# A change to a kernel

A Trainium2 kernel in Tile. Each change is traced through the code before it is run; then its result is given, and at the end why.

## The inputs

The reference program's inputs, by name, type and shape:

~~~text
L0_attn_x: float32 [1, 2048, 512]
L0_attn_Wq: float32 [2048, 512]
L0_attn_Wk: float32 [512, 512]
L0_attn_Wv: float32 [512, 512]
L0_attn_Wo: float32 [512, 2048]
L0_ffn_w_cls: float32 [64, 512]
L0_ffn_bias: float32 [64]
L0_ffn_w_gate_up: float32 [32, 512, 512]
L0_ffn_w_down: float32 [32, 256, 512]
~~~

## The kernel

This version passes the check below.

~~~python
from contextlib import ExitStack
import concourse.bass as bass
import concourse.tile as tile
from concourse import mybir
from concourse.bass import ts
from concourse.masks import make_identity
from concourse._compat import with_exitstack
F32 = mybir.dt.float32
I32 = mybir.dt.int32
BF16 = mybir.dt.bfloat16
AF = mybir.ActivationFunctionType
ALU = mybir.AluOpType
AX = mybir.AxisListType
PSUM = bass.MemoryType.PSUM
DRAM = bass.MemoryType.DRAM
P = 128
S = 2048
D = 512
H = 16
G = 4
R = H // G
HD = 128
SB = 512
NSB = S // SB
NC = SB // P
KD = D // P
E = 32
EZ = 64
TOPK = 8
CAP = 256
Q = 4
NQ = E // Q
SL = P // Q
C2 = SL + P
NCOL = NQ + 2 * E
FI = 256
NU = 10
AHEAD_W = 5
SCALE = 1.5
BIG = 16384.0
NONE = 4096
LISTED = S // P - 2
NS = P * NCOL
XW = D + E
XR = S + P
@with_exitstack
def linattn_moe(
    ctx: ExitStack,
    tc: tile.TileContext,
    x: bass.AP,
    wqT: bass.AP,
    wkT: bass.AP,
    wvT: bass.AP,
    woT: bass.AP,
    wcT: bass.AP,
    bias: bass.AP,
    wgu: bass.AP,
    wdn: bass.AP,
    cosT: bass.AP,
    sinT: bass.AP,
    out: bass.AP,
):
    nc = tc.nc
    dram = ctx.enter_context(tc.tile_pool(name="dram", bufs=1, space=DRAM))
    const = ctx.enter_context(tc.tile_pool(name="const", bufs=1))
    rows = dram.tile([XR, XW], F32, name="rows")
    acc = dram.tile([XR, D], F32, name="acc")
    slots = [dram.tile([NS, 1], I32, name=f"slots{k}") for k in range(TOPK)]
    recip = [[dram.tile([R, SL, P], F32, name=f"recip_{sb}_{g}") for g in range(G)] for sb in range(NSB)]
    ident = const.tile([P, P], F32, name="ident")
    make_identity(nc, ident)
    causal = const.tile([P, P], F32, name="causal")
    nc.gpsimd.memset(causal, 1.0)
    nc.gpsimd.affine_select(
        out=causal, in_=causal, compare_op=ALU.is_ge, fill=0.0, base=0,
        pattern=[[1, P]], channel_multiplier=-1,
    )
    before = const.tile([P, P], F32, name="before")
    nc.gpsimd.memset(before, 1.0)
    nc.gpsimd.affine_select(
        out=before, in_=before, compare_op=ALU.is_gt, fill=0.0, base=0,
        pattern=[[1, P]], channel_multiplier=-1,
    )
    ones = const.tile([P, P], F32, name="ones")
    nc.gpsimd.memset(ones, 1.0)
    pick = const.tile([P, NC, SL], F32, name="pick")
    nc.gpsimd.memset(pick, 0.0)
    for c in range(NC):
        nc.gpsimd.memset(pick[:, c, c : c + 1], 1.0)
    zend = const.tile([P, G], F32, name="zend")
    mhalf = const.tile([P, NC], F32, name="mhalf")
    nc.gpsimd.memset(mhalf, -0.5)
    off_e = const.tile([P, E], F32, name="off_e")
    nc.gpsimd.iota(off_e, pattern=[[-1, NQ], [-SL * NCOL, Q]], base=int(BIG), channel_multiplier=0,
                   allow_small_or_imprecise_dtypes=True)
    off_2 = const.tile([P, E], F32, name="off_2")
    nc.gpsimd.iota(off_2, pattern=[[1 - 2 * Q, NQ], [SL * NCOL - 2, Q]], base=SL * NCOL - NQ,
                   channel_multiplier=0, allow_small_or_imprecise_dtypes=True)
    places = const.tile([P, SL], F32, name="places")
    nc.gpsimd.iota(places, pattern=[[1, SL]], base=0, channel_multiplier=0,
                   allow_small_or_imprecise_dtypes=True)
    tok2 = const.tile([P, S // P, 2], BF16, name="tok2")
    nc.gpsimd.iota(tok2[:, :, 0], pattern=[[0, S // P]], base=0, channel_multiplier=1,
                   allow_small_or_imprecise_dtypes=True)
    nc.gpsimd.iota(tok2[:, :, 1], pattern=[[1, S // P]], base=-NONE // P, channel_multiplier=0,
                   allow_small_or_imprecise_dtypes=True)
    held = const.tile([P, NQ, 2], F32, name="held")
    nc.gpsimd.memset(held, 0.0)
    nobody_f = const.tile([P, NQ], F32, name="nobody_f")
    nc.gpsimd.iota(nobody_f, pattern=[[0, NQ]], base=S, channel_multiplier=1,
                   allow_small_or_imprecise_dtypes=True)
    bits = const.tile([P, E // 2], F32, name="bits")
    nc.gpsimd.memset(bits[:, 0:1], 1.0)
    for i in (1, 2, 4, 8):
        nc.gpsimd.tensor_scalar(bits[:, i : 2 * i], bits[:, :i], float(2 ** i), None, ALU.mult)
    mine = const.tile([P, Q], F32, name="mine")
    nc.gpsimd.memset(mine, 0.0)
    for j in range(Q):
        nc.gpsimd.memset(mine[ts(j, SL), j : j + 1], 1.0)
    tok = const.tile([P, S // P], I32, name="tok")
    nc.gpsimd.iota(tok, pattern=[[P, S // P]], base=0, channel_multiplier=1)
    nobody = const.tile([P, NCOL], I32, name="nobody")
    nc.gpsimd.iota(nobody, pattern=[[0, NCOL]], base=S, channel_multiplier=1)
    selcum = const.tile([P, E], F32, name="selcum")
    nc.gpsimd.memset(selcum, 0.0)
    bias_r = const.tile([P, EZ], F32, name="bias_r")
    wc = const.tile([P, KD, EZ], F32, name="wc")
    idx = const.tile([P, 2 * E], I32, name="idx")
    idx_8b = const.tile([P, TOPK, NQ], I32, name="idx_8b")
    idx_m_f = const.tile([P, NQ], F32, name="idx_m_f")
    ai_last = const.tile([P, TOPK], I32, name="ai_last")
    flags = const.tile([P, 4], I32, name="flags")
    slots_v = [t.rearrange("(p j) o -> p (j o)", p=P) for t in slots]
    units = ctx.enter_context(tc.tile_pool(name="units", bufs=NU))
    weights = {}
    more_units = []
    def load_pair(i):
        home = units if i % 5 < 3 else more_units[0]
        tag = "unit" if home is units else "more"
        for e in (2 * i, 2 * i + 1):
            gu = home.tile([P, KD, 2, FI // P, P], F32, tag=tag, name=f"gu_{e}")
            nc.sync.dma_start(out=gu.rearrange("p k a c f -> p k (a c f)"),
                              in_=wgu[e].rearrange("(k p) f -> p k f", p=P))
            weights[e] = gu
        dn = home.tile([P, 2, FI // P, D], F32, tag=tag, name=f"dn_{i}")
        for j in range(2):
            nc.sync.dma_start(out=dn[:, j], in_=wdn[2 * i + j].rearrange("(k p) f -> p k f", p=P))
            weights[2 * i + j] = weights[2 * i + j], dn[:, j]
    def list_further(ch, ai):
        for k in range(TOPK):
            nc.gpsimd.indirect_dma_start(
                out=slots[k][:, :],
                out_offset=bass.IndirectOffsetOnAxis(ap=ai[:, k : k + 1], axis=0),
                in_=tok[:, ch : ch + 1],
                in_offset=None,
                bounds_check=NS - 1,
                oob_is_err=False,
            )
    with ExitStack() as ph:
        wts = ph.enter_context(tc.tile_pool(name="wts", bufs=1))
        blk = ph.enter_context(tc.tile_pool(name="blk", bufs=2))
        xnp = ph.enter_context(tc.tile_pool(name="xnp", bufs=1))
        qkp = ph.enter_context(tc.tile_pool(name="qkp", bufs=2))
        zp = ph.enter_context(tc.tile_pool(name="zp", bufs=1))
        rdp = ph.enter_context(tc.tile_pool(name="rdp", bufs=NC))
        rowp = ph.enter_context(tc.tile_pool(name="rowp", bufs=NC))
        vap = ph.enter_context(tc.tile_pool(name="vap", bufs=NC))
        otp = ph.enter_context(tc.tile_pool(name="otp", bufs=G))
        stp = ph.enter_context(tc.tile_pool(name="stp", bufs=2))
        tmp = ph.enter_context(tc.tile_pool(name="tmp", bufs=2))
        sml = ph.enter_context(tc.tile_pool(name="sml", bufs=2))
        p_tr = ph.enter_context(tc.tile_pool(name="p_tr", bufs=2, space=PSUM))
        p_pj = ph.enter_context(tc.tile_pool(name="p_pj", bufs=2, space=PSUM))
        p_sc = ph.enter_context(tc.tile_pool(name="p_sc", bufs=1, space=PSUM))
        p_o = ph.enter_context(tc.tile_pool(name="p_o", bufs=2, space=PSUM))
        p_ms = ph.enter_context(tc.tile_pool(name="p_ms", bufs=1, space=PSUM))
        def load_row(ch, use):
            t = rowp.tile([P, D], F32, tag="row", name=f"x{use}_{ch}")
            nc.sync.dma_start(out=t, in_=x[ts(ch, P), :])
            return t
        def load_block(sb):
            xs = [load_row(sb * NC + c, "n") for c in range(NC)]
            if sb == 0:
                first_weights()
            cs = blk.tile([P, SB], F32, tag="cs", name=f"cs_{sb}")
            nc.sync.dma_start(out=cs, in_=cosT[:, ts(sb, SB)])
            sn = blk.tile([P, SB], F32, tag="sn", name=f"sn_{sb}")
            nc.sync.dma_start(out=sn, in_=sinT[:, ts(sb, SB)])
            return xs, cs, sn
        wk = units.tile([P, KD, G * HD], F32, tag="unit", name="wk")
        wv = units.tile([P, KD, G * HD], F32, tag="unit", name="wv")
        wq = [units.tile([P, KD, R * HD], F32, tag="unit", name=f"wq_{g}") for g in range(G)]
        wo = [units.tile([P, R, D], F32, tag="unit", name=f"wo_{g}") for g in range(G)]
        def first_weights():
            nc.sync.dma_start(out=wk, in_=wkT.rearrange("(k p) o -> p k o", p=P))
            nc.sync.dma_start(out=wq[0], in_=wqT[:, ts(0, R * HD)].rearrange("(k p) o -> p k o", p=P))
        blocks = {0: load_block(0)}
        nc.sync.dma_start(out=wv, in_=wvT.rearrange("(k p) o -> p k o", p=P))
        for g in range(1, G):
            nc.sync.dma_start(out=wq[g], in_=wqT[:, ts(g, R * HD)].rearrange("(k p) o -> p k o", p=P))
        for g in range(G):
            nc.sync.dma_start(out=wo[g], in_=woT[ts(g, R * HD), :].rearrange("(h p) o -> p h o", p=P))
        nc.sync.dma_start(out=wc, in_=wcT.rearrange("(k p) o -> p k o", p=P))
        nc.sync.dma_start(out=bias_r, in_=bias.to_broadcast([P, EZ]))
        def rstd_of(var, n, name):
            v = sml.tile([P, n], F32, tag=f"lnv{n}", name=f"lnv_{name}")
            nc.vector.tensor_scalar(v, var, 1e-5, None, ALU.add)
            r = sml.tile([P, n], F32, tag=f"lnr{n}", name=f"lnr_{name}")
            rstd_of.last = nc.gpsimd.tensor_tensor(r, v, mhalf[:, :n], ALU.pow)
            return r
        def norm_block(sb):
            xs, _, _ = blocks[sb]
            mv = sml.tile([P, NC, 2], F32, tag="mv4", name=f"mv_{sb}")
            for c in range(NC):
                st = sml.tile([P, 6], F32, tag="st", name=f"st_{sb}_{c}")
                nc.vector.bn_stats(st, xs[c])
                nc.vector.bn_aggr(mv[:, c, :], st)
            rstd = rstd_of(mv[:, :, 1], NC, f"{sb}")
            xT = xnp.tile([P, KD, SB], F32, tag="xT", name=f"xT_{sb}")
            for c in range(NC):
                xn = xs[c]
                nc.vector.tensor_scalar(
                    xn, xn, mv[:, c, 0:1], rstd[:, c : c + 1], ALU.subtract, ALU.mult
                )
                pt = p_tr.tile([P, KD, P], F32, tag="tr", name=f"pxt_{sb}_{c}")
                for k in range(KD):
                    nc.tensor.transpose(pt[:, k, :], xn[:, ts(k, P)], ident)
                nc.scalar.copy(xT[:, :, ts(c, P)], pt)
            return xT
        def values(sb, c, xT):
            pv = p_pj.tile([P, G, HD], F32, tag="pj", name=f"pv_{sb}_{c}")
            pvf = pv.rearrange("p g d -> p (g d)")
            for k in range(KD):
                nc.tensor.matmul(pvf, lhsT=xT[:, k, ts(c, P)], rhs=wv[:, k, :],
                                 start=(k == 0), stop=(k == KD - 1))
            va = vap.tile([P, G, HD], F32, tag="va", name=f"va_{sb}_{c}")
            nc.scalar.copy(va, pv)
            return va
        def rope_feature(dst, ps, sb, name):
            _, cs, sn = blocks[sb]
            b = tmp.tile([P, SB], F32, tag="rb", name=f"rb_{name}")
            hh = HD // 2
            nc.vector.tensor_tensor(dst, ps, cs, ALU.mult)
            nc.vector.tensor_tensor(b[:hh], ps[hh:], sn[hh:], ALU.mult)
            nc.vector.tensor_tensor(b[hh:], ps[:hh], sn[:hh], ALU.mult)
            nc.vector.tensor_tensor(dst, dst, b, ALU.add)
            nc.vector.tensor_scalar(b, dst, 0.0, None, ALU.min)
            nc.scalar.activation(b, b, AF.Exp)
            nc.vector.scalar_tensor_tensor(dst, dst, 0.0, b, ALU.max, ALU.add)
        def project(sb, g, xT):
            kT = qkp.tile([P, SB], F32, tag="kT", name=f"kT_{sb}_{g}")
            pk = p_pj.tile([P, SB], F32, tag="pj", name=f"pk_{sb}_{g}")
            for k in range(KD):
                nc.tensor.matmul(pk, lhsT=wk[:, k, ts(g, HD)], rhs=xT[:, k, :],
                                 start=(k == 0), stop=(k == KD - 1))
            rope_feature(kT, pk, sb, f"k{sb}_{g}")
            zT = zp.tile([P, SB], F32, tag="zT", name=f"zT_{sb}_{g}")
            nc.vector.tensor_tensor_scan(zT, ones[:, 0:1].to_broadcast([P, SB]), kT,
                                         zend[:, g : g + 1] if sb else 0.0, ALU.mult, ALU.add)
            if sb < NSB - 1:
                nc.scalar.copy(zend[:, g : g + 1], zT[:, SB - 1 :])
            qT = qkp.tile([P, R, SB], F32, tag="qT", name=f"qT_{sb}_{g}")
            for r in range(R):
                pq = p_pj.tile([P, SB], F32, tag="pj", name=f"pq_{sb}_{g}_{r}")
                for k in range(KD):
                    nc.tensor.matmul(pq, lhsT=wq[g][:, k, ts(r, HD)], rhs=xT[:, k, :],
                                     start=(k == 0), stop=(k == KD - 1))
                rope_feature(qT[:, r, :], pq, sb, f"q{sb}_{g}_{r}")
            pd = p_tr.tile([P, P], F32, tag="tr", name=f"pd_{sb}_{g}")
            for c in range(NC):
                cc = ts(c, P)
                qz = tmp.tile([P, R, P], F32, tag="qz", name=f"qz_{sb}_{g}_{c}")
                nc.vector.tensor_tensor(qz, qT[:, :, cc], zT[:, cc].unsqueeze(1).to_broadcast([P, R, P]),
                                        ALU.mult)
                for r in range(R):
                    nc.tensor.matmul(pd[ts(r, SL)], lhsT=pick[:, c, :], rhs=qz[:, r, :],
                                     start=(c == 0), stop=(c == NC - 1))
            rd = sml.tile([P, P], F32, tag="rd", name=f"rd_{sb}_{g}")
            nc.vector.tensor_scalar(rd, pd, 1e-6, None, ALU.add)
            nc.vector.reciprocal(rd, rd)
            nc.sync.dma_start(out=recip[sb][g].rearrange("r m t -> (r m) t"), in_=rd)
            rds = []
            for c in range(NC):
                t = rdp.tile([P, R, P], F32, tag="rds", name=f"rds_{sb}_{g}_{c}")
                nc.sync.dma_start(out=t, in_=recip[sb][g][:, c, :].unsqueeze(0).to_broadcast([P, R, P]))
                rds.append(t)
            return kT, qT, rds
        state = [None] * G
        def attend(sb, g, c, proj, va, oT):
            kT, qT, rds = proj
            n = f"{sb}_{g}_{c}"
            cc = ts(c, P)
            psc = p_sc.tile([P, R, P], F32, tag="sc", name=f"psc_{n}")
            nc.tensor.matmul(psc, lhsT=kT[:, cc], rhs=qT[:, :, cc], start=True, stop=True)
            at = tmp.tile([P, R, P], F32, tag="at", name=f"at_{n}")
            nc.vector.tensor_tensor(at, psc, causal.unsqueeze(1).to_broadcast([P, R, P]), ALU.mult)
            old = state[g]
            po = p_o.tile([P, R, P], F32, tag="o", name=f"po_{n}")
            if old is not None:
                nc.tensor.matmul(po, lhsT=old, rhs=qT[:, :, cc], start=True, stop=False)
            nc.tensor.matmul(po, lhsT=va[:, g, :], rhs=at, start=(old is None), stop=True)
            nc.vector.tensor_tensor(oT[:, :, cc], po, rds[c], ALU.mult)
            if sb < NSB - 1 or c < NC - 1:
                pk = p_tr.tile([P, HD], F32, tag="tr", name=f"pk_{n}")
                nc.tensor.transpose(pk, kT[:, cc], ident)
                kk = tmp.tile([P, HD], F32, tag="kk", name=f"kk_{n}")
                nc.scalar.copy(kk, pk)
                pst = p_ms.tile([P, HD], F32, tag="ms", name=f"pst_{n}")
                nc.tensor.matmul(pst, lhsT=kk, rhs=va[:, g, :], start=True, stop=True)
                new = stp.tile([P, HD], F32, tag=f"st{g}", name=f"state_{n}")
                if old is None:
                    nc.vector.tensor_copy(new, pst)
                else:
                    nc.vector.tensor_tensor(new, pst, old, ALU.add)
                state[g] = new
        def output(sb, c, oTs, between=None):
            ch = sb * NC + c
            x1 = load_row(ch, "1")
            px = p_pj.tile([P, D], F32, tag="pj", name=f"px_{ch}")
            for h in range(H):
                if between is not None and h == H // 2:
                    between()
                nc.tensor.matmul(px, lhsT=oTs[h // R][:, h % R, ts(c, P)], rhs=wo[h // R][:, h % R, :],
                                 start=(h == 0), stop=(h == H - 1))
            nc.vector.tensor_tensor(x1, px, x1, ALU.add)
            nc.scalar.dma_start(out=acc[ts(ch, P), :], in_=x1)
            st = sml.tile([P, 6], F32, tag="st", name=f"st2_{ch}")
            nc.vector.bn_stats(st, x1)
            mv = sml.tile([P, 2], F32, tag="mv", name=f"mv2_{ch}")
            nc.vector.bn_aggr(mv, st)
            rstd = rstd_of(mv[:, 1:2], 1, f"2_{ch}")
            xw = tmp.tile([P, XW], F32, tag="xw", name=f"xw_{ch}")
            nc.vector.tensor_scalar(xw[:, :D], x1, mv[:, 0:1], rstd, ALU.subtract, ALU.mult)
            return xw
        def route(ch, xw):
            pt = p_tr.tile([P, KD, P], F32, tag="tr", name=f"prt_{ch}")
            for k in range(KD):
                nc.tensor.transpose(pt[:, k, :], xw[:, ts(k, P)], ident)
            xrT = tmp.tile([P, KD, P], F32, tag="qz", name=f"xrT_{ch}")
            nc.scalar.copy(xrT, pt)
            pl = p_ms.tile([P, EZ], F32, tag="ms", name=f"pl_{ch}")
            for k in range(KD):
                nc.tensor.matmul(pl, lhsT=xrT[:, k, :], rhs=wc[:, k, :],
                                 start=(k == 0), stop=(k == KD - 1))
            nmx = sml.tile([P, 1], F32, tag="nmx", name=f"nmx_{ch}")
            nc.vector.tensor_reduce(nmx, pl, AX.X, ALU.max, negate=True)
            sc = sml.tile([P, EZ], F32, tag="scr", name=f"scr_{ch}")
            nc.scalar.activation(sc, pl, AF.Exp, bias=nmx)
            sm = sml.tile([P, 1], F32, tag="sm", name=f"sm_{ch}")
            nc.vector.tensor_reduce(sm, sc, AX.X, ALU.add)
            nc.vector.reciprocal(sm, sm)
            nc.vector.tensor_scalar(sc, sc, sm, None, ALU.mult)
            sb_ = sml.tile([P, EZ], F32, tag="sbias", name=f"sbias_{ch}")
            nc.vector.tensor_tensor(sb_, sc, bias_r, ALU.add)
            t8 = sml.tile([P, TOPK], F32, tag="t8", name=f"t8_{ch}")
            nc.vector.max(out=t8, in_=sb_)
            rest = sml.tile([P, EZ], F32, tag="rest", name=f"rest_{ch}")
            nc.vector.match_replace(out=rest, in_to_replace=t8, in_values=sb_, imm_value=-3.0e38)
            sel = sml.tile([P, EZ], F32, tag="sel", name=f"sel_{ch}")
            nc.vector.tensor_tensor(sel, sb_, rest, ALU.not_equal)
            nc.vector.tensor_tensor(sc, sc, sel, ALU.mult)
            ws = sml.tile([P, 1], F32, tag="ws", name=f"ws_{ch}")
            nc.vector.tensor_reduce(ws, sc, AX.X, ALU.add)
            nc.vector.tensor_scalar(ws, ws, 1e-20, None, ALU.add)
            nc.vector.reciprocal(ws, ws)
            nc.vector.tensor_scalar(sc, sc, ws, SCALE, ALU.mult, ALU.mult)
            wz = sml.tile([P, 1], F32, tag="wz", name=f"wz_{ch}")
            nc.vector.tensor_reduce(wz, sc[:, E:], AX.X, ALU.add)
            nc.vector.tensor_scalar(wz, wz, 1.0, None, ALU.add)
            nc.vector.tensor_scalar(xw[:, D:], sc[:, :E], wz, None, ALU.mult)
            nc.scalar.dma_start(out=rows[ts(ch, P), :], in_=xw)
            pp = p_ms.tile([P, E], F32, tag="ms", name=f"pp_{ch}")
            nc.tensor.matmul(pp, lhsT=before, rhs=sel[:, :E], start=True, stop=False)
            nc.tensor.matmul(pp, lhsT=ones, rhs=selcum, start=False, stop=True)
            nc.vector.tensor_tensor(selcum, selcum, sel[:, :E], ALU.add)
            pos = sml.tile([P, E], F32, tag="pos", name=f"pos_{ch}")
            nc.vector.tensor_copy(pos, pp)
            if ch >= LISTED:
                free = sml.tile([P, E], F32, tag="hi", name=f"free_{ch}")
                nc.vector.tensor_scalar(free, sel[:, :E], -float(NONE), float(NONE), ALU.mult, ALU.add)
                nc.vector.tensor_tensor(free, pos, free, ALU.add)
                here = tmp.tile([P, E, SL], BF16, tag="rb", name=f"here_{ch}")
                ph_ = p_ms.tile([P, NQ, 2], F32, tag="ms", name=f"ph_{ch}")
                for i in range(2):
                    es = slice(i * E // 2, (i + 1) * E // 2)
                    nc.vector.tensor_tensor(here[:, es],
                                            free[:, es].unsqueeze(2).to_broadcast([P, E // 2, SL]),
                                            places.unsqueeze(1).to_broadcast([P, E // 2, SL]), ALU.is_equal)
                    for q in range(i * NQ // 2, (i + 1) * NQ // 2):
                        nc.tensor.matmul(ph_[:, q, :],
                                         lhsT=here[:, Q * q : Q * (q + 1), :].rearrange("p e s -> p (e s)"),
                                         rhs=tok2[:, ch, :], start=True, stop=True)
                nc.vector.tensor_tensor(held, held, ph_, ALU.add)
            hi = sml.tile([P, E], F32, tag="hi", name=f"hi_{ch}")
            nc.vector.tensor_scalar(hi, pos, float(C2), float(P * NCOL - 1), ALU.is_ge, ALU.mult)
            mi = sml.tile([P, E], F32, tag="mi", name=f"mi_{ch}")
            nc.vector.scalar_tensor_tensor(mi, pos, float(SL), off_2, ALU.is_ge, ALU.mult)
            ad = sml.tile([P, E], F32, tag="ad", name=f"ad_{ch}")
            nc.vector.scalar_tensor_tensor(ad, pos, -float(NCOL), off_e, ALU.mult, ALU.add)
            nc.vector.tensor_tensor(hi, hi, mi, ALU.add)
            nc.vector.tensor_tensor(ad, ad, hi, ALU.add)
            ok = sml.tile([P, E], F32, tag="ok", name=f"ok_{ch}")
            nc.vector.scalar_tensor_tensor(ok, pos, float(CAP), sel[:, :E], ALU.is_lt, ALU.mult)
            nc.vector.tensor_tensor(ad, ad, ok, ALU.mult)
            a8 = sml.tile([P, TOPK], F32, tag="a8", name=f"a8_{ch}")
            nc.vector.max(out=a8, in_=ad)
            ai = ai_last
            if ch < S // P - 1:
                ai = sml.tile([P, TOPK], I32, tag="ai", name=f"ai_{ch}")
            nc.vector.tensor_scalar(ai, a8, -1.0, BIG, ALU.mult, ALU.add)
            return ch, ai
        def route_and_list(ch, xw):
            list_further(*route(ch, xw))
        xTs = {0: norm_block(0)}
        for t in slots_v:
            nc.gpsimd.dma_start(out=t, in_=nobody)
        zeros = tmp.tile([P, XW], F32, tag="xw", name="zeros")
        nc.gpsimd.memset(zeros, 0.0)
        nc.gpsimd.dma_start(out=rows[S:XR, :], in_=zeros)
        nc.gpsimd.dma_start(out=acc[S:XR, :], in_=zeros[:, :D])
        projs = {(0, 0): project(0, 0, xTs[0])}
        oTs = {}
        waiting = []
        for sb in range(NSB):
            last = sb == NSB - 1
            if not last:
                blocks[sb + 1] = load_block(sb + 1)
            for g in range(G):
                if g == 0:
                    vas = [values(sb, c, xTs[sb]) for c in range(NC)]
                if g + 1 < G:
                    projs[sb, g + 1] = project(sb, g + 1, xTs[sb])
                elif not last:
                    xTs[sb + 1] = norm_block(sb + 1)
                    projs[sb + 1, 0] = project(sb + 1, 0, xTs[sb + 1])
                if last and g == G - 1:
                    for i in range(2):
                        load_pair(i)
                oT = otp.tile([P, R, SB], F32, tag="oT", name=f"oT_{sb}_{g}")
                oTs[sb, g] = oT
                for c in range(NC):
                    attend(sb, g, c, projs[sb, g], vas[c], oT)
                    if g == G - 1:
                        if c != 1 and waiting:
                            route_and_list(*waiting.pop(0))
                        if c >= 1:
                            waiting.append((sb * NC + c - 1,
                                            output(sb, c - 1, [oTs[sb, i] for i in range(G)])))
            listed = []
            if last:
                for k in range(TOPK):
                    nc.sync.dma_start(out=idx_8b[:, k, :], in_=slots_v[k][:, :NQ])
                idx_m = sml.tile([P, NQ], I32, tag="idx_m", name="idx_m", bufs=1)
                nc.vector.tensor_reduce(idx_m, idx_8b.rearrange("p k c -> p c k"), AX.X, ALU.min)
                nc.vector.tensor_copy(idx_m_f, idx_m)
            xw = output(sb, NC - 1, [oTs[sb, i] for i in range(G)],
                        (lambda: listed.append(route(*waiting.pop(0)))) if last else None)
            with tc.issue_after(rstd_of.last.ins):
                for one in listed:
                    list_further(*one)
            while waiting:
                route_and_list(*waiting.pop(0))
            if last:
                route(sb * NC + NC - 1, xw)
            else:
                waiting.append((sb * NC + NC - 1, xw))
        pc = p_ms.tile([P, E], F32, tag="ms", name="pc")
        nc.tensor.matmul(pc, lhsT=ones, rhs=selcum, start=True, stop=True)
        big = sml.tile([P, 2, 2, E // 2], F32, tag="big", name="big")
        for i, n in enumerate((SL, C2)):
            nc.vector.tensor_scalar(big[:, i].rearrange("p a b -> p (a b)"), pc, float(n) + 0.5, None,
                                    ALU.is_ge)
        bigf = big.rearrange("p i a b -> p (i a) b")
        nc.vector.tensor_tensor(bigf, bigf, bits.unsqueeze(1).to_broadcast([P, 4, E // 2]), ALU.mult)
        bsum = sml.tile([P, 4], F32, tag="bsum", name="bsum")
        nc.vector.tensor_reduce(bsum, bigf, AX.X, ALU.add)
        nc.vector.tensor_copy(flags, bsum)
    more_units.append(ctx.enter_context(tc.tile_pool(name="more", bufs=6)))
    xgp = ctx.enter_context(tc.tile_pool(name="xgp", bufs=1))
    xep = ctx.enter_context(tc.tile_pool(name="xep", bufs=2))
    yp = ctx.enter_context(tc.tile_pool(name="yp", bufs=4))
    q_tr = ctx.enter_context(tc.tile_pool(name="q_tr", bufs=2, space=PSUM))
    q_gu = ctx.enter_context(tc.tile_pool(name="q_gu", bufs=2, space=PSUM))
    q_ta = ctx.enter_context(tc.tile_pool(name="q_ta", bufs=2, space=PSUM))
    q_y = ctx.enter_context(tc.tile_pool(name="q_y", bufs=2, space=PSUM))
    NF = FI // P
    M2 = CAP - C2
    EARLY = 3
    FIRST = 2
    AHEAD = Q
    idx8 = xgp.tile([P, TOPK, 2 * E], I32, name="idx8")
    idx_f = xgp.tile([P, NQ], F32, name="idx_f")
    idx_b = xgp.tile([P, NQ], I32, name="idx_b")
    idx_s = xgp.tile([P, NQ], I32, name="idx_s")
    same = xgp.tile([P, NQ, P], F32, name="same")
    _, words = nc.values_load_multi_w_load_instructions(
        flags[0:1, :], min_val=0, max_val=65535,
        skip_runtime_bounds_check_because="a sum of 16 different powers of two below 2^16",
    )
    def more(i, e):
        return (words[2 * i + e // 16] >> (e % 16)) & 1
    xg_b = [xgp.tile([P, XW], F32, name=f"xg_b{i}") for i in range(NQ)]
    xg_o = [xgp.tile([P, XW], F32, name=f"xg_o{i}") for i in range(AHEAD + 1)]
    xg_t = [xgp.tile([P, XW], F32, name=f"xg_t{i}") for i in range(AHEAD + 1)]
    for t in xg_o + xg_t:
        nc.scalar.mul(t, ident[:, 0:1].to_broadcast([P, XW]), 0.0)
    nc.vector.scalar_tensor_tensor(idx_f, held[:, :, 1], float(P), held[:, :, 0], ALU.mult, ALU.add)
    nc.vector.scalar_tensor_tensor(idx_f, idx_f, float(NONE), idx_m_f, ALU.add, ALU.min)
    nc.vector.tensor_copy(idx_b, idx_f)
    def find_same():
        dup = xep.tile([P, NQ], F32, tag="dup", name="dup")
        for i in range(NQ // Q):
            pr = q_tr.tile([P, Q, P], F32, tag="tr", name=f"pr_{i}")
            for j in range(Q):
                q = i * Q + j
                nc.tensor.matmul(pr[:, j, :], lhsT=idx_f[:, q : q + 1].to_broadcast([P, P]), rhs=ident,
                                 start=True, stop=True)
            qs = slice(i * Q, (i + 1) * Q)
            nc.vector.tensor_tensor(same[:, qs, :], pr, idx_f[:, qs].unsqueeze(2).to_broadcast([P, Q, P]),
                                    ALU.is_equal)
            later = yp.tile([P, Q, P], F32, tag="z", name=f"later_{i}", bufs=2)
            nc.vector.tensor_tensor(later, same[:, qs, :], before.unsqueeze(1).to_broadcast([P, Q, P]),
                                    ALU.mult)
            nc.vector.tensor_reduce(dup[:, qs], later, AX.X, ALU.max)
        row = xep.tile([P, NQ], F32, tag="row", name="row")
        nc.vector.tensor_tensor(row, nobody_f, idx_f, ALU.subtract)
        nc.vector.tensor_tensor(row, row, dup, ALU.mult)
        nc.vector.tensor_tensor(row, row, idx_f, ALU.add)
        nc.vector.tensor_copy(idx_s, row)
    def column(e, i):
        return idx[:, 2 * e + i : 2 * e + i + 1]
    def gather(t, i, n):
        return nc.gpsimd.indirect_dma_start(
            out=t,
            out_offset=None,
            in_=rows[:, :],
            in_offset=bass.IndirectOffsetOnAxis(ap=i, axis=0),
            bounds_check=n - 1,
            oob_is_err=False,
        )
    def gather_over(e):
        with tc.If(more(0, e)):
            gather(xg_o[e % (AHEAD + 1)], column(e, 0), S)
            gather(xg_t[e % (AHEAD + 1)], column(e, 1), S)
    def scatter(y, i):
        nc.gpsimd.indirect_dma_start(
            out=acc[:, :],
            out_offset=bass.IndirectOffsetOnAxis(ap=i, axis=0),
            in_=y,
            in_offset=None,
            bounds_check=XR - 1,
            compute_op=ALU.add,
        )
    def transposed(n, xg, xeT, m):
        pt = q_tr.tile([P, KD, P], F32, tag="tr", name=f"pe_{n}")
        for k in range(KD):
            nc.tensor.transpose(pt[:, k, :], xg[:, ts(k, P)], ident)
        nc.vector.tensor_copy(xeT, pt[:, :, :m])
    def group_up(q):
        xg = xg_b[q]
        xeT = xep.tile([P, KD, P], F32, tag="xeT_b", name=f"xeT_b{q}")
        transposed(f"b{q}", xg, xeT, P)
        wg = xep.tile([P, Q], F32, tag="wg", name=f"wg_{q}")
        nc.vector.tensor_tensor(wg, xg[:, D + Q * q : D + Q * (q + 1)], mine, ALU.mult)
        w = xep.tile([P, 1], F32, tag="w", name=f"w_{q}")
        nc.vector.tensor_reduce(w, wg, AX.X, ALU.add)
        acts = []
        for c in range(NF):
            pu = q_gu.tile([P, 2, P], F32, tag="gu", name=f"pu_b{q}_{c}")
            for k in range(KD):
                for j in range(Q):
                    nc.tensor.matmul(pu[ts(j, SL)], lhsT=xeT[:, k, ts(j, SL)],
                                     rhs=weights[Q * q + j][0][:, k, :, c, :],
                                     start=(k == 0), stop=(k == KD - 1))
            act = xep.tile([P, P], F32, tag=f"act_b{c}", name=f"act_b{q}_{c}")
            nc.scalar.activation(act, pu[:, 0, :], AF.Silu)
            nc.vector.scalar_tensor_tensor(act, act, w, pu[:, 1, :], ALU.mult, ALU.mult)
            acts.append(act)
        return acts
    def group_down(q, acts):
        py = q_y.tile([P, D], F32, tag="y", name=f"py_b{q}")
        for c, act in enumerate(acts):
            pa = q_ta.tile([P, P], F32, tag="ta", name=f"pa_{q}_{c}")
            nc.tensor.transpose(pa, act, ident)
            aT = xep.tile([P, P], F32, tag="aT_b", name=f"aT_b{q}_{c}")
            nc.scalar.copy(aT, pa)
            for j in range(Q):
                nc.tensor.matmul(py[ts(j, SL), :], lhsT=aT[:, ts(j, SL)], rhs=weights[Q * q + j][1][:, c, :],
                                 start=(c == 0), stop=(c == NF - 1))
        y = yp.tile([P, D], F32, tag="y", name=f"y_b{q}")
        nc.vector.tensor_copy(y, py)
        ps = q_y.tile([P, D], F32, tag="y", name=f"ps_{q}")
        nc.tensor.matmul(ps, lhsT=same[:, q, :], rhs=y, start=True, stop=True)
        z = yp.tile([P, D], F32, tag="z", name=f"z_{q}", bufs=2)
        if q < NQ - 1:
            nc.scalar.copy(z, ps)
            scatter(z, idx_s[:, q : q + 1])
        else:
            nc.vector.tensor_tensor(z, ps, so_far, ALU.add)
            last = nc.gpsimd.indirect_dma_start(
                out=out,
                out_offset=bass.IndirectOffsetOnAxis(ap=idx_s[:, q : q + 1], axis=0),
                in_=z,
                in_offset=None,
                bounds_check=S - 1,
                oob_is_err=False,
            )
            tc.add_manual_dep(last.ins, copied.ins.name,
                              mybir.DependencyInfo(mybir.DependencyClass.Sync, mybir.DependencyReason.DATA),
                              reason="rows of the output are written after the copy")
    def over(e, parts):
        n = f"{e}_{len(parts)}"
        m = sum(k for _, k in parts)
        xeT = xep.tile([P, KD, P + M2], F32, tag="xeT", name=f"xeT_{n}")
        at = 0
        for i, (xg, k) in enumerate(parts):
            transposed(f"{n}_{i}", xg, xeT[:, :, at : at + k], k)
            at += k
        aTs = []
        for c in range(NF):
            pu = q_gu.tile([P, 2, P + M2], F32, tag="gu", name=f"pu_{n}_{c}")
            for a in range(2):
                for k in range(KD):
                    nc.tensor.matmul(pu[:, a, :m], lhsT=weights[e][0][:, k, a, c, :], rhs=xeT[:, k, :m],
                                     start=(k == 0), stop=(k == KD - 1))
            aT = xep.tile([P, P + M2], F32, tag=f"aT{c}", name=f"aT_{n}_{c}")
            nc.scalar.activation(aT[:, :m], pu[:, 0, :m], AF.Silu)
            nc.vector.tensor_tensor(aT[:, :m], aT[:, :m], pu[:, 1, :m], ALU.mult)
            aTs.append(aT)
        at = 0
        pys = []
        for i, (xg, k) in enumerate(parts):
            pys.append(q_y.tile([P, D], F32, tag="y", name=f"py_{n}_{i}"))
        for c in range(NF):
            at = 0
            for py, (xg, k) in zip(pys, parts):
                nc.tensor.matmul(py[:k, :], lhsT=aTs[c][:, at : at + k], rhs=weights[e][1][:, c, :],
                                 start=(c == 0), stop=(c == NF - 1))
                at += k
        for i, (py, (xg, k)) in enumerate(zip(pys, parts)):
            y = yp.tile([P, D], F32, tag="y", name=f"y_{n}_{i}")
            if i:
                nc.vector.tensor_scalar(y[:k], py[:k], xg[:k, D + e : D + e + 1], None, ALU.mult)
            else:
                nc.scalar.mul(y[:k], py[:k], xg[:k, D + e : D + e + 1])
            scatter(y[:k], column(e, i)[:k])
    for i in range(2, AHEAD_W):
        load_pair(i)
    for q in range(EARLY):
        g = gather(xg_b[q], idx_b[:, q : q + 1], XR)
    with tc.issue_after(g.ins):
        list_further(S // P - 1, ai_last)
        for q in range(EARLY, NQ):
            gather(xg_b[q], idx_b[:, q : q + 1], XR)
    ahead = group_up(0)
    find_same()
    for q in range(FIRST):
        group_down(q, ahead)
        ahead = group_up(q + 1) if q + 1 < FIRST else None
    for k in range(TOPK):
        nc.scalar.dma_start(out=idx8[:, k, :], in_=slots_v[k][:, NQ:])
    nc.vector.tensor_reduce(idx, idx8.rearrange("p k c -> p c k"), AX.X, ALU.min)
    for e in range(AHEAD):
        gather_over(e)
    for q in range(NQ):
        if q < NQ - 1:
            for e in range(Q * q, E if q == NQ - 2 else Q * (q + 1)):
                if e + AHEAD < E:
                    gather_over(e + AHEAD)
                one = xg_o[e % (AHEAD + 1)], P
                two = xg_t[e % (AHEAD + 1)], M2
                with tc.If(more(0, e)):
                    with tc.If(more(1, e)) as cond:
                        over(e, [one, two])
                    with cond.Else():
                        over(e, [one])
        else:
            so_far = xg_o[0][:, :D]
            nc.gpsimd.indirect_dma_start(
                out=so_far,
                out_offset=None,
                in_=acc[:, :],
                in_offset=bass.IndirectOffsetOnAxis(ap=idx_b[:, q : q + 1], axis=0),
                bounds_check=XR - 1,
                oob_is_err=False,
            )
            copied = nc.sync.dma_start(out=out, in_=acc[:S, :])
        if ahead:
            group_down(q, ahead)
        for i in range(2 * q, 2 * q + 2):
            if i + AHEAD_W < E // 2:
                load_pair(i + AHEAD_W)
        if FIRST <= q + 1 < NQ:
            ahead = group_up(q + 1)
def _rope_tables():
    import numpy as np
    inv = np.float32(1.0) / np.power(
        np.float32(10000.0), np.arange(0, HD, 2, dtype=np.float32) / np.float32(HD)
    )
    freqs = np.outer(inv.astype(np.float32), np.arange(S, dtype=np.float32))
    cos, sin = np.cos(freqs), np.sin(freqs)
    return (
        np.ascontiguousarray(np.concatenate([cos, cos], 0), dtype=np.float32),
        np.ascontiguousarray(np.concatenate([sin, -sin], 0), dtype=np.float32),
    )
def kernel(**inputs):
    import numpy as np
    import concourse.bacc as bacc
    from concourse.bass_utils import run_bass_kernel_spmd
    given = {name: np.asarray(a) for name, a in inputs.items()}
    cosT, sinT = _rope_tables()
    arrays = {
        "x": given["L0_attn_x"].reshape(S, D),
        "wqT": given["L0_attn_Wq"].T,
        "wkT": given["L0_attn_Wk"].T,
        "wvT": given["L0_attn_Wv"].T,
        "woT": given["L0_attn_Wo"].T,
        "wcT": given["L0_ffn_w_cls"].T,
        "bias": given["L0_ffn_bias"].reshape(1, EZ),
        "wgu": given["L0_ffn_w_gate_up"],
        "wdn": given["L0_ffn_w_down"],
        "cosT": cosT,
        "sinT": sinT,
    }
    arrays = {f"in_{name}_dram": np.ascontiguousarray(a) for name, a in arrays.items()}
    nc = bacc.Bacc("TRN2", target_bir_lowering=False, num_devices=1)
    args = [
        nc.dram_tensor(name, a.shape, mybir.dt.from_np(a.dtype), kind="ExternalInput").ap()
        for name, a in arrays.items()
    ]
    args.append(nc.dram_tensor("out_0_dram", (S, D), F32, kind="ExternalOutput").ap())
    with tile.TileContext(nc) as tc:
        linattn_moe(tc, *args)
    r = run_bass_kernel_spmd(nc, [arrays], core_ids=[0])
    return r.results[0]["out_0_dram"].reshape(1, S, D)
~~~

## The check

Each version is built for the chip and then run in the instruction-level simulator with its race detector on. The run must end, and the outputs must be finite and agree with the reference within bounds. A version can fail by a data race, a semaphore race, a deadlock, NaN or inf, wrong values, a read of memory that it has not written, or a refusal by the build. The simulator fills memory that was never written with NaN and refuses most reads of bytes that still belong to an earlier tile. Tile gives a tile its slot at its first write; tiles of one tag take their slots in the order in which the code first writes them, while other ready work may be reordered; a deadlock over slots is found when the kernel is built. The race detector takes semaphore waits and drains, with what follows from them, as order. Queue order serves between TensorE's matmuls and transposes, except in the row-tile case below; on another engine it does not order a compute instruction's write after an earlier compute instruction's read, whatever the distance. It also counts as data races, when nothing orders them, two engines on one PSUM bank and 32-partition quadrant, reads included; two matmuls from different row tiles of one tiling mode into one bank and quadrant; and two Pool instructions in which different Q7 cores both read or both write the same 16 partitions, the cores being counted from each operand's start partition. A wait on an engine's compute instruction covers its earlier compute instructions. Most reads of SBUF or PSUM bytes last written under another tensor's name are refused, padding included.

## Change 1, to the kernel above

~~~diff
--- before.py
+++ after.py
@@ -19,6 +19,7 @@
 H = 16
 G = 4
 R = H // G
+T = 64
 HD = 128
 SB = 512
 NSB = S // SB
@@ -69,12 +70,7 @@
     recip = [[dram.tile([R, SL, P], F32, name=f"recip_{sb}_{g}") for g in range(G)] for sb in range(NSB)]
     ident = const.tile([P, P], F32, name="ident")
     make_identity(nc, ident)
-    causal = const.tile([P, P], F32, name="causal")
-    nc.gpsimd.memset(causal, 1.0)
-    nc.gpsimd.affine_select(
-        out=causal, in_=causal, compare_op=ALU.is_ge, fill=0.0, base=0,
-        pattern=[[1, P]], channel_multiplier=-1,
-    )
+    causal = const.tile([P, T], F32, name="causal")
     before = const.tile([P, P], F32, name="before")
     nc.gpsimd.memset(before, 1.0)
     nc.gpsimd.affine_select(
@@ -162,17 +158,17 @@
         xnp = ph.enter_context(tc.tile_pool(name="xnp", bufs=1))
         qkp = ph.enter_context(tc.tile_pool(name="qkp", bufs=2))
         zp = ph.enter_context(tc.tile_pool(name="zp", bufs=1))
-        rdp = ph.enter_context(tc.tile_pool(name="rdp", bufs=NC))
+        rdp = ph.enter_context(tc.tile_pool(name="rdp", bufs=NC - 1))
         rowp = ph.enter_context(tc.tile_pool(name="rowp", bufs=NC))
         vap = ph.enter_context(tc.tile_pool(name="vap", bufs=NC))
         otp = ph.enter_context(tc.tile_pool(name="otp", bufs=G))
         stp = ph.enter_context(tc.tile_pool(name="stp", bufs=2))
         tmp = ph.enter_context(tc.tile_pool(name="tmp", bufs=2))
         sml = ph.enter_context(tc.tile_pool(name="sml", bufs=2))
-        p_tr = ph.enter_context(tc.tile_pool(name="p_tr", bufs=2, space=PSUM))
+        p_tr = ph.enter_context(tc.tile_pool(name="p_tr", bufs=1, space=PSUM))
         p_pj = ph.enter_context(tc.tile_pool(name="p_pj", bufs=2, space=PSUM))
-        p_sc = ph.enter_context(tc.tile_pool(name="p_sc", bufs=1, space=PSUM))
-        p_o = ph.enter_context(tc.tile_pool(name="p_o", bufs=2, space=PSUM))
+        p_sc = ph.enter_context(tc.tile_pool(name="p_sc", bufs=2, space=PSUM))
+        p_o = ph.enter_context(tc.tile_pool(name="p_o", bufs=1, space=PSUM))
         p_ms = ph.enter_context(tc.tile_pool(name="p_ms", bufs=1, space=PSUM))
         def load_row(ch, use):
             t = rowp.tile([P, D], F32, tag="row", name=f"x{use}_{ch}")
@@ -194,6 +190,14 @@
         def first_weights():
             nc.sync.dma_start(out=wk, in_=wkT.rearrange("(k p) o -> p k o", p=P))
             nc.sync.dma_start(out=wq[0], in_=wqT[:, ts(0, R * HD)].rearrange("(k p) o -> p k o", p=P))
+        upto = tmp.tile([P, P], F32, tag="qz", name="upto")
+        nc.gpsimd.memset(upto, 1.0)
+        nc.gpsimd.affine_select(
+            out=upto, in_=upto, compare_op=ALU.is_ge, fill=0.0, base=0,
+            pattern=[[1, P]], channel_multiplier=-1,
+        )
+        for a in range(P // T):
+            nc.gpsimd.tensor_copy(causal[ts(a, T)], upto[ts(a, T), ts(a, T)])
         blocks = {0: load_block(0)}
         nc.sync.dma_start(out=wv, in_=wvT.rearrange("(k p) o -> p k o", p=P))
         for g in range(1, G):
@@ -244,9 +248,16 @@
             nc.vector.tensor_tensor(b[:hh], ps[hh:], sn[hh:], ALU.mult)
             nc.vector.tensor_tensor(b[hh:], ps[:hh], sn[:hh], ALU.mult)
             nc.vector.tensor_tensor(dst, dst, b, ALU.add)
-            nc.vector.tensor_scalar(b, dst, 0.0, None, ALU.min)
-            nc.scalar.activation(b, b, AF.Exp)
+            nc.scalar.activation(b, dst, AF.Relu, scale=-1.0)
+            nc.scalar.activation(b, b, AF.Exp, scale=-1.0)
             nc.vector.scalar_tensor_tensor(dst, dst, 0.0, b, ALU.max, ALU.add)
+        def by_token(sb, g, kT):
+            pk = p_tr.tile([P, NC, HD], F32, tag="tr", name=f"pk_{sb}_{g}")
+            for c in range(NC):
+                nc.tensor.transpose(pk[:, c, :], kT[:, ts(c, P)], ident)
+            kk = tmp.tile([P, NC, HD], F32, tag="kk", name=f"kk_{sb}_{g}", bufs=1)
+            nc.scalar.copy(kk, pk)
+            return kk
         def project(sb, g, xT):
             kT = qkp.tile([P, SB], F32, tag="kT", name=f"kT_{sb}_{g}")
             pk = p_pj.tile([P, SB], F32, tag="pj", name=f"pk_{sb}_{g}")
@@ -266,7 +277,7 @@
                     nc.tensor.matmul(pq, lhsT=wq[g][:, k, ts(r, HD)], rhs=xT[:, k, :],
                                      start=(k == 0), stop=(k == KD - 1))
                 rope_feature(qT[:, r, :], pq, sb, f"q{sb}_{g}_{r}")
-            pd = p_tr.tile([P, P], F32, tag="tr", name=f"pd_{sb}_{g}")
+            pd = p_ms.tile([P, P], F32, tag="ms", name=f"pd_{sb}_{g}")
             for c in range(NC):
                 cc = ts(c, P)
                 qz = tmp.tile([P, R, P], F32, tag="qz", name=f"qz_{sb}_{g}_{c}")
@@ -275,7 +286,7 @@
                 for r in range(R):
                     nc.tensor.matmul(pd[ts(r, SL)], lhsT=pick[:, c, :], rhs=qz[:, r, :],
                                      start=(c == 0), stop=(c == NC - 1))
-            rd = sml.tile([P, P], F32, tag="rd", name=f"rd_{sb}_{g}")
+            rd = sml.tile([P, P], F32, tag="rd", name=f"rd_{sb}_{g}", bufs=1)
             nc.vector.tensor_scalar(rd, pd, 1e-6, None, ALU.add)
             nc.vector.reciprocal(rd, rd)
             nc.sync.dma_start(out=recip[sb][g].rearrange("r m t -> (r m) t"), in_=rd)
@@ -286,33 +297,42 @@
                 rds.append(t)
             return kT, qT, rds
         state = [None] * G
-        def attend(sb, g, c, proj, va, oT):
+        def attend(sb, g, c, proj, kk, va, oT):
             kT, qT, rds = proj
             n = f"{sb}_{g}_{c}"
-            cc = ts(c, P)
-            psc = p_sc.tile([P, R, P], F32, tag="sc", name=f"psc_{n}")
-            nc.tensor.matmul(psc, lhsT=kT[:, cc], rhs=qT[:, :, cc], start=True, stop=True)
-            at = tmp.tile([P, R, P], F32, tag="at", name=f"at_{n}")
-            nc.vector.tensor_tensor(at, psc, causal.unsqueeze(1).to_broadcast([P, R, P]), ALU.mult)
+            halves = range(P // T)
+            half = [slice(c * P + a * T, c * P + (a + 1) * T) for a in halves]
             old = state[g]
-            po = p_o.tile([P, R, P], F32, tag="o", name=f"po_{n}")
-            if old is not None:
-                nc.tensor.matmul(po, lhsT=old, rhs=qT[:, :, cc], start=True, stop=False)
-            nc.tensor.matmul(po, lhsT=va[:, g, :], rhs=at, start=(old is None), stop=True)
-            nc.vector.tensor_tensor(oT[:, :, cc], po, rds[c], ALU.mult)
-            if sb < NSB - 1 or c < NC - 1:
-                pk = p_tr.tile([P, HD], F32, tag="tr", name=f"pk_{n}")
-                nc.tensor.transpose(pk, kT[:, cc], ident)
-                kk = tmp.tile([P, HD], F32, tag="kk", name=f"kk_{n}")
-                nc.scalar.copy(kk, pk)
-                pst = p_ms.tile([P, HD], F32, tag="ms", name=f"pst_{n}")
-                nc.tensor.matmul(pst, lhsT=kk, rhs=va[:, g, :], start=True, stop=True)
-                new = stp.tile([P, HD], F32, tag=f"st{g}", name=f"state_{n}")
-                if old is None:
-                    nc.vector.tensor_copy(new, pst)
-                else:
-                    nc.vector.tensor_tensor(new, pst, old, ALU.add)
-                state[g] = new
+            psk = p_sc.tile([P, R * T + 2 * HD], F32, tag="sc", name=f"psk_{n}")
+            psc = psk[:, : R * T].rearrange("p (r t) -> p r t", r=R)
+            pst = psk[:, R * T :].rearrange("p (a d) -> p a d", a=2)
+            for a in halves:
+                nc.tensor.matmul(psc[ts(a, T)], lhsT=kT[:, half[a]], rhs=qT[:, :, half[a]],
+                                 start=True, stop=True)
+            n_new = 2 if sb < NSB - 1 or c < NC - 1 else 1
+            for a in range(n_new):
+                to = slice(0, (a + 1) * T)
+                nc.tensor.matmul(pst[:, a], lhsT=kk[to, c], rhs=va[to, g, :], start=True, stop=True)
+            new = stp.tile([P, 2, HD], F32, tag=f"st{g}", name=f"state_{n}")
+            if old is None:
+                nc.vector.tensor_copy(new, pst)
+            else:
+                nc.vector.tensor_tensor(new[:, :n_new], pst[:, :n_new],
+                                        old[:, 1:].to_broadcast([P, n_new, HD]), ALU.add)
+            state[g] = new
+            at = tmp.tile([P, R, T], F32, tag="at", name=f"at_{n}")
+            nc.vector.tensor_tensor(at, psc, causal.unsqueeze(1).to_broadcast([P, R, T]), ALU.mult)
+            pos = []
+            for a in halves:
+                po = p_o.tile([P, R, T], F32, tag=f"o{a}", name=f"po_{n}_{a}")
+                before_half = (old[:, 1] if old is not None else None, new[:, 0])[a]
+                if before_half is not None:
+                    nc.tensor.matmul(po, lhsT=before_half, rhs=qT[:, :, half[a]], start=True, stop=False)
+                pos.append((po, before_half is None))
+            for a, (po, first) in enumerate(pos):
+                nc.tensor.matmul(po, lhsT=va[ts(a, T), g, :], rhs=at[ts(a, T)], start=first, stop=True)
+            for a, (po, first) in enumerate(pos):
+                nc.vector.tensor_tensor(oT[:, :, half[a]], po, rds[c][:, :, ts(a, T)], ALU.mult)
         def output(sb, c, oTs, between=None):
             ch = sb * NC + c
             x1 = load_row(ch, "1")
@@ -438,8 +458,9 @@
                         load_pair(i)
                 oT = otp.tile([P, R, SB], F32, tag="oT", name=f"oT_{sb}_{g}")
                 oTs[sb, g] = oT
+                kk = by_token(sb, g, projs[sb, g][0])
                 for c in range(NC):
-                    attend(sb, g, c, projs[sb, g], vas[c], oT)
+                    attend(sb, g, c, projs[sb, g], kk, vas[c], oT)
                     if g == G - 1:
                         if c != 1 and waiting:
                             route_and_list(*waiting.pop(0))
~~~

### Trace

1. Hunks in order.
- `T = 64` is added.
- `causal` shrinks to [128,64] and loses its own fill.
- `rdp` goes from 4 to 3 slots. PSUM: `p_tr` 2→1, `p_sc` 1→2, `p_o` 2→1 per tag.
- `upto` (tag "qz") is filled on Pool; two Pool copies write `causal`.
- `rope_feature`: the min moves to ScalarE as `Relu`, then `Exp`, both with scale -1.
- `by_token`: four transposes into one "tr" tile, copied to `kk` [128,4,128], bufs=1.
- `pd` moves from "tr" to "ms"; `rd` gets bufs=1.
- `attend` is rewritten: `psk` holds scores and two states in one tile, state tiles are [128,2,128], `po` has tags "o0" and "o1".
- The main loop calls `by_token` before each group's `attend` calls.

2. PSUM banks. "tr" 1, "pj" 2, "sc" 2, "o0" 1, "o1" 1, "ms" 1: 8 of 8. `psk` has 4·64 + 2·128 = 512 fp32 columns, one bank. `pk` in `by_token` is 4·128 fp32, one bank. The count fits exactly.

3. SBUF per partition. `rdp` −2048 B, "at" 2×2048 → 2×1024 (−2048), `causal` −256, "rd" −512, "kk" 2×512 → 2048 (+1024), `stp` 4 tags × 2 × 512 more (+4096). Net +256 B, too small to sum.

4. The mask. `upto[p,j]` is 1 where j ≥ p. `causal[0:64]` takes `upto[0:64,0:64]`, `causal[64:128]` takes `upto[64:128,64:128]`, so row p holds j ≥ p mod 64. In each copy input and output start at the same partition (0, then 64). The two copies cover different partitions. Every byte of `causal` is written before `attend` reads it. `upto` frees its "qz" slot after two Pool copies that need nothing from later code.

5. Feature map. exp(−relu(−x)) equals exp(min(x,0)). `activation(b, dst, Relu)` overwrites `b` after the vector add that read it and reads `dst` from the same add; both are tile dependencies. The Trainium skill, "ScalarE: Activation LUTs", states that relu sits in every table set.

6. `attend` values, chunk c. `psc[0:64]` = keys of half 0 × queries of half 0; `psc[64:128]` likewise for half 1; contraction over 128 rows, different column tiles, different quadrants. `pst[:,0]` = `kk[0:64,c]`ᵀ`va[0:64]`, `pst[:,1]` = `kk[0:128,c]`ᵀ`va[0:128]`. `new[:,0]` = old full + first half, `new[:,1]` = old full + whole chunk. Half 0 output: `old[:,1]`ᵀq plus in-half term; half 1: `new[:,0]`ᵀq plus in-half term. The algebra matches the old form. All `psk` matmuls use `start=True, stop=True`, so clearing the bank's bits loses no sum. First trip (0,g,0): `n_new`=2, `tensor_copy(new, pst)` reads written columns. Last trip (3,g,3): `n_new`=1, only `new[:,0]` is written and only it is read.

7. Row tiles. In `psk`, `pst[:,0]` is a 64-row matmul at row 0 and the others use 128 rows; only one 64-row tile writes that bank, and all start at row 0. The 64-row matmuls `va[0:64]` and `va[64:128]` write "o0" and "o1", separate live tiles and so separate banks. That closes the row-tile question.

8. "kk" with one slot: `kk_{sb}_{g+1}` is written after the four `attend` calls of group g, whose `pst` matmuls release it; they do not need the later tile. "tr" with one slot: `pxt`, `pk`, `prt` are each freed by a ScalarE copy, the `kk` copy needing the earlier group's `pst` matmuls only.

9. `rdp` with 3 slots. `project` writes `rds_{sb}_{g}_0..3` by DMA; each is freed by `tensor_tensor(oT..., po, rds[c]...)`. Code order: `project(0,0)` writes four, `project(0,1)` four more, then `attend(0,0,0..3)`. `rds_0_0_3` needs the slot of `rds_0_0_0`, freed in `attend(0,0,0)`. Does that `attend` need anything behind the held DMA? It needs `kT`, `qT`, `va`, `kk_0_0`, "sc", "at", "o0/o1", `oT`. "ms" is not used by it any more. The rest of `project(0,1)` needs "rb", "qz", "pj", "zT", "ms", "rd". `rd_0_1` (one slot) waits for the DMA of `rd_0_0` to `recip`, which needs no `rds` slot. With 4 slots the `rds_0_1_*` DMAs were already held until `attend(0,0,*)`; with 3 each waits one `attend` longer: `rds_0_1_0` follows `attend(0,0,1)`, `rds_0_1_2` follows `attend(0,0,3)`, `rds_0_1_3` follows `attend(0,1,0)`.

10. The group boundary, g=3, where `route` and `output` interleave. Code order at sb=0: `norm_block(1)`, `project(1,0)`, `by_token(0,3)`, `attend(0,3,*)` with `output` and `route`. "ms" first-write order: `pd_1_0`, then `pl`, `pp`. `pd_1_0` is freed by `tensor_scalar(rd, pd, ...)`, needing the "rd" slot, freed by the DMA of `rd_0_3` to `recip[0][3]`; no `attend` is involved. `pd_1_0` needs `qT_1_0`, slot of `qT_0_2` (2 slots), freed by `attend(0,2,*)`, earlier in code. `rds_0_3_3` waits on `attend(0,3,0)`, which needs `pk_0_3` after `pxt_1_0..3`; these need `xT_1`, freed by `project(0,3)`'s matmuls, and `xs` rows loaded at the block's start. `attend(0,3,0)` writes `oT_0_3`, fourth slot. For sb=1, `oT_1_0` needs `oT_0_0`, freed by `output(0,3)`, which needs `attend(0,3,3)` and `rds_0_3_3`; `rds_1_0_0..2` follow `attend(0,3,1..3)`, and `rds_1_0_3` follows `attend(1,0,0)`. No cycle appears.

11. Waiting `route` at c=0 of g=3 (chunk 3, held from sb=0 in "xw"): it takes `prt` after `pk_1_3`, `xrT` in "qz" after `project(2,0)`'s `qz` tiles, `pl` after `pd_2_0`. `pd_2_0` needs `qT_2_0` ← `attend(1,2,*)` ← `rds_1_2_*`, none depending on `route`. `values` for sb=1 waits on "va" slots freed by `attend(0,3,*)`; "pj" order `pq_1_0`, `px_0..3`, `pv` holds. These chains all point to earlier code, except the held `rds` DMAs, on which their own `attend` and, by the tag's order, the later `rds` DMAs depend. At the last block, `load_pair(0..1)` on the same sync queue waits on `units` slots, as a separate chain; `rds_3_3_3` waits only on `attend(3,3,0)`.

12. `pd` in "ms": four matmul groups, one per quadrant, `start=(c == 0)`, own bank for its lifetime. `psk` is read only by VectorE; `at` reads `psc` after all matmuls into the tile. `old[:, 1:]` broadcast is an SBUF input beside one PSUM input, which is legal.

13. Weighing. No fault follows from the printed lines. The tightest points are the 3-slot `rdp`, closed by the scheduler placing `attend(…,0)` ahead of the held fourth DMA, and the 64-row matmuls, closed by `tag=f"o{a}"`. A smaller risk remains in the mixed 64-row and 128-row writes to `psk`. The forecast is a pass, with a build-time deadlock or a bank conflict as the less likely outcomes.

Verdict before the run: it passes the check (chance of passing: 70 in 100).

### Result

The version passed the check. It also gave the right result on a Trainium2 chip.

## Why change 1 passed

A near version failed with a data race:

~~~text
PsumBankConflict: PSUM bank conflict (core 0): PE WRITE(po_0_0_0_561) and the earlier PE WRITE(po_0_0_0_561) both use PSUM bank 5, partitions 0-31, and nothing orders them: the earlier instruction is PE instruction #103 and engine PE is only synchronized with PE instructions through #100. PSUM collision: two Tensor Engine matmuls from different row tiles (stationary operands at SBUF partitions 0 and 64, tiling mode 64x128) write the same PSUM bank quadrant (partitions 0-127 and 0-127) without ordering. The PE array runs different row tiles of one tiling mode concurrently; on trn2 this is NRT error 1004 (PSUM_COLLISION) at 4 or more fp32 columns per matmul and silently wrong sums at 1-2 colum [cut]
~~~

From that version to this one (the hunks that bear on the fault; 4 others are left out):

~~~diff
--- before.py
+++ after.py
@@ -167,8 +167,7 @@
         sml = ph.enter_context(tc.tile_pool(name="sml", bufs=2))
         p_tr = ph.enter_context(tc.tile_pool(name="p_tr", bufs=1, space=PSUM))
-        p_st = ph.enter_context(tc.tile_pool(name="p_st", bufs=1, space=PSUM))
         p_pj = ph.enter_context(tc.tile_pool(name="p_pj", bufs=2, space=PSUM))
-        p_sc = ph.enter_context(tc.tile_pool(name="p_sc", bufs=1, space=PSUM))
-        p_o = ph.enter_context(tc.tile_pool(name="p_o", bufs=2, space=PSUM))
+        p_sc = ph.enter_context(tc.tile_pool(name="p_sc", bufs=2, space=PSUM))
+        p_o = ph.enter_context(tc.tile_pool(name="p_o", bufs=1, space=PSUM))
         p_ms = ph.enter_context(tc.tile_pool(name="p_ms", bufs=1, space=PSUM))
         def load_row(ch, use):
@@ -292,29 +298,20 @@
             return kT, qT, rds
         state = [None] * G
-        def attend(sb, g, c, proj, va, oT):
+        def attend(sb, g, c, proj, kk, va, oT):
             kT, qT, rds = proj
             n = f"{sb}_{g}_{c}"
-            cc = ts(c, P)
             halves = range(P // T)
             half = [slice(c * P + a * T, c * P + (a + 1) * T) for a in halves]
-            psk = p_sc.tile([P, (R * T + HD)], F32, tag="sc", name=f"psk_{n}")
+            old = state[g]
+            psk = p_sc.tile([P, R * T + 2 * HD], F32, tag="sc", name=f"psk_{n}")
             psc = psk[:, : R * T].rearrange("p (r t) -> p r t", r=R)
+            pst = psk[:, R * T :].rearrange("p (a d) -> p a d", a=2)
             for a in halves:
                 nc.tensor.matmul(psc[ts(a, T)], lhsT=kT[:, half[a]], rhs=qT[:, :, half[a]],
                                  start=True, stop=True)
-            nc.tensor.transpose(psk[:, R * T :], kT[:, cc], ident)
-            at = tmp.tile([P, R, T], F32, tag="at", name=f"at_{n}")
-            nc.vector.tensor_tensor(at, psc, causal.unsqueeze(1).to_broadcast([P, R, T]), ALU.mult)
-            kk = tmp.tile([P, HD], F32, tag="kk", name=f"kk_{n}")
-            nc.scalar.copy(kk, psk[:, R * T :])
-            po = p_o.tile([P, P // T, R, T], F32, tag="o", name=f"po_{n}")
-            old = state[g]
-            if old is not None:
-                nc.tensor.matmul(po[:, 0], lhsT=old[:, 1], rhs=qT[:, :, half[0]], start=True, stop=False)
             n_new = 2 if sb < NSB - 1 or c < NC - 1 else 1
-            pst = p_st.tile([P, 2, HD], F32, tag="pst", name=f"pst_{n}")
             for a in range(n_new):
                 to = slice(0, (a + 1) * T)
-                nc.tensor.matmul(pst[:, a], lhsT=kk[to], rhs=va[to, g, :], start=True, stop=True)
+                nc.tensor.matmul(pst[:, a], lhsT=kk[to, c], rhs=va[to, g, :], start=True, stop=True)
             new = stp.tile([P, 2, HD], F32, tag=f"st{g}", name=f"state_{n}")
             if old is None:
@@ -324,10 +321,17 @@
                                         old[:, 1:].to_broadcast([P, n_new, HD]), ALU.add)
             state[g] = new
-            nc.tensor.matmul(po[:, 1], lhsT=new[:, 0], rhs=qT[:, :, half[1]], start=(old is None), stop=False)
+            at = tmp.tile([P, R, T], F32, tag="at", name=f"at_{n}")
+            nc.vector.tensor_tensor(at, psc, causal.unsqueeze(1).to_broadcast([P, R, T]), ALU.mult)
+            pos = []
             for a in halves:
-                nc.tensor.matmul(po[:, a], lhsT=va[ts(a, T), g, :], rhs=at[ts(a, T)],
-                                 start=False, stop=(a == 1))
-            nc.vector.tensor_tensor(oT[:, :, cc].rearrange("p r (a t) -> p a r t", a=P // T), po,
-                                    rds[c].rearrange("p r (a t) -> p a r t", a=P // T), ALU.mult)
+                po = p_o.tile([P, R, T], F32, tag=f"o{a}", name=f"po_{n}_{a}")
+                before_half = (old[:, 1] if old is not None else None, new[:, 0])[a]
+                if before_half is not None:
+                    nc.tensor.matmul(po, lhsT=before_half, rhs=qT[:, :, half[a]], start=True, stop=False)
+                pos.append((po, before_half is None))
+            for a, (po, first) in enumerate(pos):
+                nc.tensor.matmul(po, lhsT=va[ts(a, T), g, :], rhs=at[ts(a, T)], start=first, stop=True)
+            for a, (po, first) in enumerate(pos):
+                nc.vector.tensor_tensor(oT[:, :, half[a]], po, rds[c][:, :, ts(a, T)], ALU.mult)
         def output(sb, c, oTs, between=None):
             ch = sb * NC + c
~~~

The weakest place is the pair of 64-row matmuls `nc.tensor.matmul(po, lhsT=va[ts(a, T), g, :], rhs=at[ts(a, T)], start=first, stop=True)`. Their operands start at SBUF partitions 0 and 64, so they are different row tiles of one tiling mode. The rule comes from the message and from the Trainium skill, "PSUM — Partial Sum Buffer": different row tiles must not write one PSUM bank at the same time, and queue order does not separate them.

The line that keeps it right is `po = p_o.tile([P, R, T], F32, tag=f"o{a}", ...)`: each half has its own tag and so its own bank.

The near version had `po = p_o.tile([P, P // T, R, T], F32, tag="o", ...)`, 2·4·64 = 512 fp32, one bank, written through `po[:, a]` by both halves. The message names two PE writes of `po_0_0_0_561` in bank 5, stationary operands at partitions 0 and 64, mode 64x128, which is the shape of that pair alone. Disjoint columns did not help.

The two tags cost no extra bank, since `p_o` goes from one tag with `bufs=2` to two tags with `bufs=1`. The bank freed by dropping `p_st` gives "sc" its second slot, and `pst` shares `psk` (256 + 256 columns): tr 1, pj 2, sc 2, o0, o1, ms give 8. In `psk` only `pst[:, 0]` is a 64-row matmul, so no second row tile of that mode writes the bank.

The trace in hindsight. The forecast was right. Step 7 decided it: the matmuls on `va[0:64]` and `va[64:128]` write "o0" and "o1", separate banks, which removes the fault the near version's message shows. 

Steps 9 to 11 and 13 rested on the scheduler placing `attend` work ahead of the held fourth `rds` DMA, which no printed line shows; the successful build settles that three `rdp` slots give no deadlock. Step 3 skipped the SBUF sum at +256 B; the build found room. The doubt in step 13 about 64-row and 128-row writes sharing `psk` is settled for the race detector, and the chip run gave the right result.

To carry over. When a change splits a 128-row contraction into matmuls whose operands start at partitions 0 and 64, check that each writes its own PSUM tile and bank; separate columns of one tile and TensorE queue order do not keep row tiles apart.
